# A change to a kernel

A Trainium2 kernel in raw Bass. Each change is traced through the code before it is run; then its result is given, and at the end why.

## The inputs

The reference program's inputs, by name, type and shape:

~~~text
x: float32 [32, 112, 256]
ctx_512: float32 [32, 375, 128]
L0_attn_W_in: float32 [768, 256]
L0_attn_W_out: float32 [256, 256]
L0_attn_W_g1: float32 [128, 256]
L0_attn_W_g2: float32 [256, 128]
L0_attn_ln_w: float32 [256]
L0_xattn_Wq: float32 [256, 256]
L0_xattn_bq: float32 [256]
L0_xattn_Wk: float32 [128, 256]
L0_xattn_bk: float32 [256]
L0_xattn_Wv: float32 [128, 256]
L0_xattn_bv: float32 [256]
L0_xattn_Wo: float32 [256, 256]
L0_xattn_bo: float32 [256]
L0_ffn_W1: float32 [1024, 256]
L0_ffn_b1: float32 [1024]
L0_ffn_W2: float32 [256, 1024]
L0_ffn_b2: float32 [256]
L0_ffn_scale: float32 []
~~~

## The kernel

This version passes the check below. Parts that the changes do not touch are left out, as marked.

~~~python
import numpy as np
import concourse.bass as bass
from concourse import mybir
from contextlib import ExitStack
F32 = mybir.dt.float32
BF16 = mybir.dt.bfloat16
I32 = mybir.dt.int32
ALU = mybir.AluOpType
ACT = mybir.ActivationFunctionType
AX = mybir.AxisListType
B, S, E = 32, 112, 256
D = 128
H = E // D
KE = E // 128
# ... lines 15 to 20 left out
LEFT = [[(0, 1, 112, 64, 63)], [(0, 2, 64, 32, 31)], [(0, 3, 32, 16, 15)], [(0, 7, 16, 8, 7)]]
# ... lines 22 to 24 left out
LEVELS = len(LEFT) + 1
LOG_MAX = 20.0
GATE_MAX = 40.0
SEG = 4
GT = 2 * S
GROUPS = B // 2
def tokens_of(run):
    first, blocks, stride, length, _ = run
    return [first + n * stride + i for n in range(blocks) for i in range(length)]
def constants():
    f = np.float32
    ident = np.eye(128, dtype=f)
    mask = np.zeros((S, LEVELS, S), np.int32)
    for n in range(LEVELS - 1):
# ... lines 39 to 46 left out
    mask[:, LEVELS - 1, :] = (s // BASE == t // BASE) & (s <= t)
    assert (mask.sum(1) == (s <= t)).all()
    masks = np.repeat(mask[:, :, None, :], SEG, axis=2).reshape(S, LEVELS * SEG * S)
# ... lines 50 to 61 left out
def after(eng, sem, value):
    if not isinstance(value, int) or value > 0:
        eng.wait_ge(sem, value)
def apart(eng, m):
    eng.sem_inc(m.passed, 1)
def there(g, n):
    return not isinstance(g, int) or 0 <= g < n
def steps(eng, first, lo, hi, last, step):
    for g in range(first, lo):
        step(g, g // 2, g % 2)
    with eng.Fori(0, (hi - lo) // 2) as i:
        for k in range(2):
            step(i * 2 + (lo + k), i + lo // 2, k)
    for g in range(hi, last):
        step(g, g // 2, g % 2)
def blocks(seg, run):
    first, n, stride, length, _ = run
    a = seg[:, :, first:first + length]
    return bass.AP(tensor=a.tensor, offset=a.offset, ap=[list(a.ap[0]), list(a.ap[1]), [stride, n], list(a.ap[2])])
def cuts(seg, run):
    _, n, stride, length, cut = run
    a = seg[:, :, cut:cut + 1]
    return bass.AP(tensor=a.tensor, offset=a.offset, ap=[list(a.ap[0]), list(a.ap[1]), [stride, n], [0, length]])
class Memory:
    pass
def gla_phase(nc, m, ctx, io):
    def sb(name, shape, dt=F32):
        return ctx.enter_context(nc.sbuf_tensor(name, shape, dt))
    def sem(name):
        return ctx.enter_context(nc.semaphore(name))
    W = SEG * S
    w_in = sb("w_in", [128, KE, 3 * E])
    w_out = sb("w_out", [128, KE, E])
    w_g1 = sb("w_g1", [128, KE, D])
    w_g2 = sb("w_g2", [128, E])
    ln_w = sb("ln_w", [128, KE])
    masks = sb("masks", [S, LEVELS, W], I32)
    keep = sb("keep", [128, W])
    xT = [sb(f"xT{k}", [128, KE, GT]) for k in range(2)]
    xr = [sb(f"xr{k}", [S, 2, E]) for k in range(2)]
    pre = sb("pre", [128, 2, W])
    ex = sb("ex", [128, 2, W])
    lp = sb("lp", [128, 2, W])
    sg = sb("sg", [128, 2, W])
    kk = sb("kk", [128, SEG, S])
    qq = sb("qq", [128, SEG, S])
    cum = sb("cum", [128, SEG, S])
    dist = sb("dist", [128, LEVELS, SEG, S])
    dec = sb("dec", [128, LEVELS + 1, SEG, S])
    kh = [sb(f"kh{k}", [128, LEVELS, SEG, S]) for k in range(2)]
    qh = [sb(f"qh{k}", [128, LEVELS, SEG, S]) for k in range(2)]
    aT = [sb(f"aT{k}", [S, W]) for k in range(2)]
    vv = [sb(f"vv{k}", [S, 2 * E]) for k in range(2)]
    g1 = sb("g1", [128, GT])
    gpre = sb("gpre", [S, 2 * E])
    gex = sb("gex", [S, 2 * E])
    gate = [sb(f"gate{k}", [S, 2 * E]) for k in range(2)]
    og = sb("og", [S, 2, E])
    on = sb("on", [S, 2, E])
    onT = sb("onT", [128, KE, GT])
    r1 = sb("r1", [S, 2, E])
    x1 = [sb(f"x1{k}", [S, 2, E]) for k in range(2)]
    st = sb("st", [S, 2, 2, 6])
    mv = sb("mv", [S, 2, 2, 2])
    lnv = sb("lnv", [S, 2, 2])
    rstd = sb("rstd", [S, 2, 2])
    names = ("w_here zeroed lnw_folded q_ps lg_ps v_ps g1_ps gate_ps a_ps o_ps onT_ps att_ps x1T_ps "
             "pre_lg pre_q e_done l_done f_done k_done q_done cum_done dist_done dec_done hats_done a_masked "
             "gpre_done gex_done glog_done gate_done v_sb g1_sb og_done st_done mv_done lnv_done rstd_done on_done "
             "onT_sb r1_done st2_done mv2_done lnv2_done rstd2_done x1_done x1T_sb x1_kept").split()
    s = {n: sem("g_" + n) for n in names}
    xT_in = [sem(f"g_xT_in{k}") for k in range(2)]
    xr_in = [sem(f"g_xr_in{k}") for k in range(2)]
    q_bank, lg_bank, v_bank, g1_bank, gate_bank, a0, a1, o_bank = m.bank
    a_bank = [a0, a1]
    N = GROUPS
    def seg(ap):
        return ap.rearrange("p (g s) -> p g s", g=SEG)
    with nc.Block() as block:
        @block.sync
        def _(sp):
            sp.dma_start(w_in[:, :, :], io["W_inT"].rearrange("(k p) n -> p k n", p=128)).then_inc(s["w_here"], 16)
            sp.dma_start(w_g1[:, :, :], io["W_g1T"].rearrange("(k p) n -> p k n", p=128)).then_inc(s["w_here"], 16)
            sp.dma_start(w_g2[:, :], io["W_g2T"]).then_inc(s["w_here"], 16)
            sp.dma_start(w_out[:, :, :], io["W_outT"].rearrange("(k p) n -> p k n", p=128)).then_inc(s["w_here"], 16)
            sp.dma_start(ln_w[:, :], io["ln_w"]).then_inc(s["w_here"], 16)
# ... lines 148 to 180 stand in the diff
                    after(pe, s["v_sb"], g + 1 if there(g, N) else N)
                    for e in range(KE):
                        for b in range(2):
                            mm = pe.transpose(v_bank[:, (e * 2 + b) * S:(e * 2 + b + 1) * S], x1[k][:, b, e * 128:(e + 1) * 128],
                                              m.ident[0:S, 0:S])
                    mm.then_inc(s["x1T_ps"], 1)
                if there(g, N):
                    pe.wait_ge(s["hats_done"], g + 1)
                    for l in range(LEVELS):
                        turn = g * LEVELS + l
                        after(pe, s["a_masked"], turn - 1)
                        for j in range(SEG):
                            mm = pe.matmul(a_bank[(k * LEVELS + l) % 2][0:S, j * S:(j + 1) * S], kh[k][:, l, j, :], qh[k][:, l, j, :],
                                           start=True, stop=True)
                        mm.then_inc(s["a_ps"], 1)
                if there(n, N):
                    after(pe, s["onT_sb"], n - 2)
                    for e in range(KE):
                        mm = pe.matmul(g1_bank[:, 0:GT], w_g1[:, e, :], xT[nk][:, e, :], start=(e == 0), stop=(e == KE - 1))
                    mm.then_inc(s["g1_ps"], 1)
                    after(pe, s["x1T_sb"], n - 2)
                    for b in range(2):
                        for e in range(KE):
                            mm = pe.matmul(v_bank[0:S, b * E:(b + 1) * E], xT[nk][:, e, b * S:(b + 1) * S], w_in[:, e, 0:E],
                                           start=(e == 0), stop=(e == KE - 1))
                    mm.then_inc(s["v_ps"], 1)
                    pe.wait_ge(s["g1_sb"], n + 1)
                    after(pe, s["r1_done"], n - 2)
                    for b in range(2):
                        mm = pe.matmul(gate_bank[0:S, b * E:(b + 1) * E], g1[:, b * S:(b + 1) * S], w_g2[:, :], start=True, stop=True)
                    mm.then_inc(s["gate_ps"], 1)
                if there(g - 1, N):
                    pe.wait_ge(s["on_done"], g)
                    for e in range(KE):
                        for b in range(2):
                            mm = pe.transpose(g1_bank[:, (e * 2 + b) * S:(e * 2 + b + 1) * S], on[:, b, e * 128:(e + 1) * 128],
                                              m.ident[0:S, 0:S])
                    mm.then_inc(s["onT_ps"], 1)
                if there(g, N):
                    pe.wait_ge(s["a_masked"], g * LEVELS + LEVELS)
                    pe.wait_ge(s["v_sb"], g + 1)
                    after(pe, s["og_done"], g)
                    for b in range(2):
                        for h in range(H):
                            j = h * 2 + b
                            c = b * E + h * D
                            mm = pe.matmul(o_bank[0:S, c:c + D], aT[k][:, j * S:(j + 1) * S], vv[k][:, c:c + D], start=True, stop=True)
                    mm.then_inc(s["o_ps"], 1)
                if there(g - 1, N):
                    pe.wait_ge(s["onT_sb"], g)
                    pe.wait_ge(s["gpre_done"], g + 2 if there(g + 1, N) else N)
                    for b in range(2):
                        for e in range(KE):
                            mm = pe.matmul(gate_bank[0:S, b * E:(b + 1) * E], onT[:, e, b * S:(b + 1) * S], w_out[:, e, :],
# ... lines 235 to 241 stand in the diff
                dve.memset(kh[k][:, :, :, :], 0.0)
                dve.memset(qh[k][:, :, :, :], 0.0)
                dve.memset(aT[k][:, :], 0.0)
            dve.memset(dist[:, :, :, :], 0.0).then_inc(s["zeroed"], 1)
            dve.wait_ge(s["w_here"], WTS)
            for e in range(KE):
                mul = dve.tensor_scalar(w_out[:, e, :], w_out[:, e, :], ln_w[:, e:e + 1], None, ALU.mult)
            mul.then_inc(s["lnw_folded"], 1)
# ... lines 250 to 261 stand in the diff
                    dve.tensor_tensor(og[:, :, :].rearrange("p b e -> p (b e)"), o_bank[0:S, :], gate[nk][:, :], ALU.mult).then_inc(s["og_done"], 1)
                    dve.wait_ge(s["og_done"], g)
                    for b in range(2):
                        bn = dve.bn_stats(st[:, 0, b, :], og[:, b, :])
                    bn.then_inc(s["st_done"], 1)
                    dve.wait_ge(s["st_done"], g)
                    apart(dve, m)
# ... lines 269 to 274 stand in the diff
                            dve.wait_ge(s["rstd_done"], g)
                            after(dve, s["onT_ps"], g - 1)
                            for b in range(2):
                                ts = dve.tensor_scalar(on[:, b, :], og[:, b, :], mv[:, 0, b, 0:1], rstd[:, 0, b:b + 1], ALU.subtract, ALU.mult)
                            ts.then_inc(s["on_done"], 1)
                        dve.wait_ge(s["a_ps"], g * LEVELS + l + 1)
                        after(dve, s["a_masked"], g * LEVELS + l)
                        if l == 0:
                            after(dve, s["o_ps"], g - 1)
                        apart(dve, m)
                        dve.copy_predicated(aT[k][:, :], masks[:, l, :], a_bank[(k * LEVELS + l) % 2][0:S, 0:W]).then_inc(s["a_masked"], 1)
                elif there(g - 1, N):
                    dve.wait_ge(s["rstd_done"], g)
                    after(dve, s["onT_ps"], g - 1)
# ... lines 289 to 304 stand in the diff
                        for run in RIGHT[l]:
# ... lines 306 to 311 stand in the diff
                if there(g - 1, N):
                    dve.wait_ge(s["att_ps"], g)
                    dve.wait_ge(xr_in[nk], nhalf_prev(g, half, k) * 16 + 16)
                    dve.tensor_tensor(r1[:, :, :].rearrange("p b e -> p (b e)"), gate_bank[0:S, :], xr[nk][:, :, :].rearrange("p b e -> p (b e)"), ALU.add).then_inc(s["r1_done"], 1)
                    dve.wait_ge(s["r1_done"], g)
                    for b in range(2):
                        bn = dve.bn_stats(st[:, 1, b, :], r1[:, b, :])
                    bn.then_inc(s["st2_done"], 1)
                    dve.wait_ge(s["st2_done"], g)
                    apart(dve, m)
                    for b in range(2):
                        bn = dve.bn_aggr(mv[:, 1, b, :], st[:, 1, b, :])
                    bn.then_inc(s["mv2_done"], 1)
                    dve.wait_ge(s["rstd2_done"], g)
                    after(dve, s["x1T_ps"], g - 2)
                    after(dve, s["x1_kept"], g - 2)
                    for b in range(2):
                        ts = dve.tensor_scalar(x1[nk][:, b, :], r1[:, b, :], mv[:, 1, b, 0:1], rstd[:, 1, b:b + 1], ALU.subtract, ALU.mult)
# ... lines 330 to 336 stand in the diff
            act.wait_ge(s["zeroed"], 1)
            def step(g, half, k):
                n, nk = g + 1, 1 - k
                if there(g - 1, N):
                    act.wait_ge(s["mv_done"], g)
                    act.activation(lnv[:, 0, :], mv[:, 0, :, 1], ACT.Ln, bias=m.eps[0:S, :]).then_inc(s["lnv_done"], 1)
# ... lines 343 to 358 stand in the diff
                    act.activation(m.x1T[:, :, bass.ds((g - 2) * GT, GT)], v_bank[:, 0:W].rearrange("p (k n) -> p k n", k=KE), ACT.Copy).then_inc(s["x1T_sb"], 1)
                if there(n, N):
                    act.wait_ge(s["g1_ps"], n + 1)
                    after(act, s["gate_ps"], n)
                    act.activation(g1[:, :], g1_bank[:, 0:GT], ACT.Copy).then_inc(s["g1_sb"], 1)
# ... lines 364 to 373 stand in the diff
                    act.activation(onT[:, :, :], g1_bank[:, 0:W].rearrange("p (k n) -> p k n", k=KE), ACT.Copy).then_inc(s["onT_sb"], 1)
                if there(n, N):
                    act.wait_ge(s["gpre_done"], n + 1)
                    act.activation(gex[:, :], gpre[:, :], ACT.Exp, scale=-1.0).then_inc(s["gex_done"], 1)
                    act.wait_ge(s["gex_done"], n + 1)
                    act.activation(gex[:, :], gex[:, :], ACT.Ln, bias=m.one[0:S, :]).then_inc(s["glog_done"], 1)
# ... lines 380 to 392 stand in the diff
            def step(g, half, k):
                n, nk = g + 1, 1 - k
# ... lines 395 to 413 stand in the diff
SHIFT_ROW = TERMS * DK
CHUNK = [0, 128, SC - 128]
CHUNKS = len(CHUNK)
UNITS = NH // 4
SLOTS = UNITS * CHUNKS
VW = DK + 1
PIECES = 6
PAIRS = B // 2
def attention_phase(nc, m, ctx, io):
    def sb(name, shape, dt=F32):
        return ctx.enter_context(nc.sbuf_tensor(name, shape, dt))
    def sem(name):
        return ctx.enter_context(nc.semaphore("a_" + name))
    W = 4 * S
    wk = sb("wk", [C, E])
    wv = sb("wv", [C, E])
    wq = sb("wq", [128, KE, E])
    wo = sb("wo", [128, UNITS, E])
    sel = sb("sel", [128, 128])
    vmask = sb("vmask", [128, CHUNKS])
    bk = sb("bk", [128, KE])
    bq = sb("bq", [128, KE])
    bqs = sb("bqs", [128, KE])
    idb = sb("idb", [128, 128], BF16)
    ctxK = sb("ctxK", [C, 2 * SC])
    ctxV = sb("ctxV", [C, 2 * SC])
    kf = sb("kf", [128, KE, 2 * SC])
    kr = sb("kr", [128, KE, 2 * SC])
    kp = sb("kp", [128, 3, KE, 2 * SC], BF16)
    qf = sb("qf", [128, KE, GT])
    qr = sb("qr", [128, KE, GT])
    qp = sb("qp", [128, 3, KE, GT], BF16)
    KS = [sb(f"KS{k}", [SHIFT_ROW + 1, NH, 2 * SC], BF16) for k in range(2)]
    QS = [sb(f"QS{k}", [SHIFT_ROW + 1, NH, GT], BF16) for k in range(2)]
    V = [sb(f"V{k}", [128, 2, CHUNKS, NH, VW]) for k in range(2)]
    RING = 3
    PT = [sb(f"PT{k}", [128, W]) for k in range(RING)]
    nm = sb("nm", [S, NH], BF16)
    mT = sb("mT", [NH, S], BF16)
    aT = sb("aT", [128, W])
    lz = sb("lz", [128, W])
    rz = sb("rz", [128, W])
    aN = sb("aN", [128, W])
    r2 = sb("r2", [S, E])
    x2 = [sb(f"x2{k}", [S, E]) for k in range(2)]
    st = sb("st_a", [S, 6])
    mv = sb("mv_a", [S, 2])
    lnv = sb("lnv_a", [S, 1])
    rstd = sb("rstd_a", [S, 1])
    kscr = nc.dram_tensor("k_parts", (PAIRS, 3, KE, 128, 2 * SC), BF16, kind="Internal").ap()
    qscr = nc.dram_tensor("q_parts", (PAIRS, 3, KE, 128, GT), BF16, kind="Internal").ap()
    names = ("w_here ready bq_scaled ctxK_in ctxV_in k_ps q_ps v_ps k_sb q_sb v_sb k1 k2r k2 k3 q1 q2r q2 q3 "
             "kscr_in qscr_in stack_in max_ps max_done mT_ps mT_sb st_ps pt_done pv_ps aT_done zb_ps lz_done rz_done "
             "aN_done wo_ps r2_done st_done mv_done lnv_done rstd_done x2_done x2T_ps x2T_sb x2_kept").split()
    s = {n: sem(n) for n in names}
    mrow_in = [sem(f"mrow_in{j}") for j in range(2)]
    lt_out = [sem(f"lt_out{j}") for j in range(2)]
    st_bank, mx_bank, pv_bank, pj_bank, misc = m.bank[0:2], m.bank[2:4], m.bank[4], m.bank[5:7], m.bank[7]
    N = PAIRS
    NW = 8 * 16
    def pieces(p, j):
        if j == 0:
            todo = [("k", p + 2, (t, b), t * 2 + b) for t in range(KE) for b in range(2)] + [("q", p + 2, t, t) for t in range(KE)]
        else:
            todo = [("v", p + 1, (b, c), b * CHUNKS + c) for b in range(2) for c in range(CHUNKS)]
        return {2 * i: x + ((i % 2),) for i, x in enumerate(todo)}
    COUNT = {"k": 4, "q": 2, "v": 6}
    with nc.Block() as block:
        @block.sync
        def _(sp):
            for dst, src in ((wk[:, :], io["Wk"]), (wv[:, :], io["Wv"]), (wq[:, :, :], io["Wq"].rearrange("(k p) n -> p k n", p=128)),
                             (wo[:, :, :], io["Wo_units"]), (sel[:, :], io["c_sel"]), (vmask[:, :], io["c_vmask"]),
                             (bk[:, :], io["bk"]), (bq[:, :], io["bq"])):
                sp.dma_start(dst, src).then_inc(s["w_here"], 16)
            def step(p, half, k):
                nk = 1 - k
                if there(p + 2, N):
                    after(sp, s["k_ps"], (p + 2) * 4)
                    apart(sp, m)
                    sp.dma_start(ctxK[:, :], io["ctxT"][:, bass.ds((p + 2) * 2 * SC, 2 * SC)]).then_inc(s["ctxK_in"], 16)
                if there(p + 1, N):
                    after(sp, s["st_ps"], p * 2 * SLOTS)
                    apart(sp, m)
                    sp.wait_ge(s["kscr_in"], (p + 2) * 32)
                    apart(sp, m)
                    sp.wait_ge(s["qscr_in"], (p + 2) * 16)
                    for t in range(TERMS):
                        rows = slice(t * DK, (t + 1) * DK)
                        apart(sp, m)
                        sp.dma_start(KS[nk][rows, :, :], kscr[bass.ds(p + 1, 1), K_PART[t]].rearrange("a t (h d) n -> d (a t h) n", d=DK)).then_inc(s["stack_in"], 16)
                        apart(sp, m)
                        sp.dma_start(QS[nk][rows, :, :], qscr[bass.ds(p + 1, 1), Q_PART[t]].rearrange("a t (h d) n -> d (a t h) n", d=DK)).then_inc(s["stack_in"], 16)
                    after(sp, s["v_ps"], (p + 1) * 6)
                    apart(sp, m)
                    sp.dma_start(ctxV[:, :], io["ctxT"][:, bass.ds((p + 1) * 2 * SC, 2 * SC)]).then_inc(s["ctxV_in"], 16)
                for j in range(2):
                    b = p * 2 + j - 1
                    if there(b, B):
                        sp.wait_ge(s["x2_done"], b + 1)
                        for part in range(2):
                            first = 1 + 2 * LR * part
                            apart(sp, m)
                            sp.dma_start(m.lt[part, bass.ds(b, 1)].rearrange("a t e -> t (a e)"), x2[1 - j][first:first + 2 * LR:2, :]).then_inc(lt_out[1 - j], 16)
                if there(p + 2, N):
                    for t in range(KE):
                        sp.wait_ge(s["k3"], (p + 2) * 2 + t + 1)
                        apart(sp, m)
                        sp.dma_start(kscr[bass.ds(p + 2, 1), :, t].rearrange("a c p n -> p (a c) n"), kp[:, :, t, :]).then_inc(s["kscr_in"], 16)
                    sp.wait_ge(s["q3"], p + 3)
                    apart(sp, m)
                    sp.dma_start(qscr[bass.ds(p + 2, 1)].rearrange("a c t p n -> p (a c t) n"), qp[:, :, :, :].rearrange("p c t n -> p (c t) n")).then_inc(s["qscr_in"], 16)
            steps(sp, -2, 2, N - 2, N + 1, step)
# ... lines 526 to 528 left out
        def _(pe):
            pe.wait_ge(s["w_here"], NW)
            pe.wait_ge(s["ready"], 1)
            def project(kind, q, args, i, turn, prior_sem, prior_value):
# ... lines 533 to 538 left out
                elif kind == "q":
                    for e in range(KE):
                        mm = pe.matmul(pj[:, 0:GT], wq[:, e, args * 128:(args + 1) * 128], m.x1T[:, e, bass.ds(q * GT, GT)], start=(e == 0), stop=(e == KE - 1))
                    mm.then_inc(s["q_ps"], 1)
                else:
                    b, c = args
                    pe.wait_ge(s["ctxV_in"], (q + 1) * 16)
                    pe.matmul(pj[:, 0:E], ctxV[:, b * SC + CHUNK[c]:b * SC + CHUNK[c] + 128], wv[:, :], start=True, stop=True).then_inc(s["v_ps"], 1)
            def weigh(b, k, j, slot):
# ... lines 548 to 550 left out
                if slot == 0:
                    pe.wait_ge(s["v_sb"], (b + 1) * 3)
# ... lines 553 to 557 left out
            def step(p, half, k):
                nk = 1 - k
                for j in range(2):
                    b = p * 2 + j
                    work = pieces(p, j)
                    for slot in range(SLOTS):
# ... lines 564 to 574 left out
                        if there(b - 1, B) and slot == 0:
                            weigh(b - 1, k if j else nk, 1 - j, SLOTS - 1)
                        elif there(b, B) and slot:
                            weigh(b, k, j, slot - 1)
                        if there(b + 1, B) and slot < NH // 2:
                            kk, jj = (k, 1) if j == 0 else (nk, 0)
                            if slot == 0 and j == 1:
                                pe.wait_ge(s["stack_in"], (p + 2) * TERMS * 2 * 16)
                            for h in (2 * slot, 2 * slot + 1):
                                after(pe, s["max_done"], (b + 1) * NH + h - 1)
                                pe.matmul(mx_bank[h % 2][0:S, 0:SC], QS[kk][0:SHIFT_ROW, h, jj * S:(jj + 1) * S],
                                          KS[kk][0:SHIFT_ROW, h, jj * SC:(jj + 1) * SC], start=True, stop=True).then_inc(s["max_ps"], 1)
# ... lines 587 to 590 left out
                        if there(b - 1, B):
                            if slot == 1:
# ... lines 593 to 595 left out
                                pe.matmul(misc[:, 0:W], sel[:, :], aT[:, :], start=True, stop=True).then_inc(s["zb_ps"], 1)
# ... lines 597 to 612 left out
            def last_piece(p, j, slot):
                i = slot // 2
                if j == 0:
                    if i < 2:
                        return s["v_sb"], (p + 1) * 6 - 1 + i
# ... lines 618 to 620 left out
                if i < 2:
                    return s["q_sb"], (min(p + 2, N - 1) if isinstance(p, int) else p + 2) * 2 + i + 1
                return s["v_sb"], (p + 1) * 6 + i - 1
            steps(pe, -2, 2, N - 2, N + 1, step)
        @block.vector
        def _(dve):
# ... lines 627 to 629 left out
            for k in range(2):
                dve.memset(KS[k][SHIFT_ROW:SHIFT_ROW + 1, :, :], 1.0)
                for j in range(2):
                    for c in range(CHUNKS):
                        dve.tensor_scalar(V[k][:, j, c, :, DK], V[k][:, j, c, :, DK], 0.0, vmask[:, c:c + 1], ALU.mult, ALU.add) if False else \
                            dve.tensor_copy(V[k][:, j, c, :, DK:DK + 1], vmask[:, c:c + 1].to_broadcast([128, NH, 1]))
            dve.tensor_scalar(bqs[:, :], bq[:, :], DK ** -0.5, None, ALU.mult).then_inc(s["ready"], 1)
            def step(p, half, k):
                for j in range(2):
                    b = p * 2 + j
                    for slot in range(SLOTS):
# ... lines 641 to 646 left out
                        if there(b - 1, B):
                            if slot == 4:
                                dve.wait_ge(s["rz_done"], b)
                                after(dve, s["wo_ps"], b - 1)
                                dve.tensor_tensor(aN[:, :], aT[:, :], rz[:, :], ALU.mult).then_inc(s["aN_done"], 1)
                            if slot == 6:
                                dve.wait_ge(s["wo_ps"], b)
                                dve.tensor_tensor(r2[:, :], misc[0:S, 0:E], m.xres[:, bass.ds(b - 1, 1), :].rearrange("p a e -> p (a e)"), ALU.add).then_inc(s["r2_done"], 1)
# ... lines 655 to 657 left out
                                apart(dve, m)
                                dve.bn_aggr(mv[:, :], st[:, :]).then_inc(s["mv_done"], 1)
                            if slot == 8:
# ... lines 661 to 663 left out
                                if there(b - 3, B):
                                    dve.wait_ge(lt_out[1 - j], ((b - 1) // 2 if isinstance(b, int) else p + j - 1) * 32)
                                dve.tensor_scalar(x2[1 - j][:, :], r2[:, :], mv[:, 0:1], rstd[:, 0:1], ALU.subtract, ALU.mult).then_inc(s["x2_done"], 1)
            steps(dve, -2, 2, N - 2, N + 1, step)
        @block.scalar
        def _(act):
# ... lines 670 to 672 left out
            def step(p, half, k):
                nk = 1 - k
                for j in range(2):
                    b = p * 2 + j
                    work = pieces(p, j)
                    for slot in range(SLOTS):
                        if there(b, B):
# ... lines 680 to 682 left out
                            act.activation(PT[(j * SLOTS + slot) % RING][:, :], st_bank[slot % 2][:, 0:W], ACT.Exp).then_inc(s["pt_done"], 1)
                        if there(b - 1, B):
                            if slot == 0:
                                act.wait_ge(s["pv_ps"], b * SLOTS)
                                after(act, s["aN_done"], b - 1)
                                act.activation(aT[:, :], pv_bank[:, 0:W], ACT.Copy).then_inc(s["aT_done"], 1)
                            if slot == 2:
                                act.wait_ge(s["zb_ps"], b)
                                act.activation(lz[:, :], misc[:, 0:W], ACT.Ln).then_inc(s["lz_done"], 1)
                                act.wait_ge(s["lz_done"], b)
                                after(act, s["aN_done"], b - 1)
                                act.activation(rz[:, :], lz[:, :], ACT.Exp, scale=-1.0).then_inc(s["rz_done"], 1)
                            if slot == 7:
# ... lines 696 to 699 left out
                                act.activation(rstd[:, :], lnv[:, :], ACT.Exp, scale=-0.5).then_inc(s["rstd_done"], 1)
                            if slot == 10 and not there(b, B):
                                pass
                        if there(b + 1, B) and slot == 9:
                            jj, kk = (1, k) if j == 0 else (0, nk)
# ... lines 705 to 709 left out
                            act.dma_start(QS[kk][SHIFT_ROW:SHIFT_ROW + 1, :, jj * S:(jj + 1) * S], mT[:, :]).then_inc(mrow_in[jj], 16)
                        if there(b - 1, B) and slot == 11:
                            act.wait_ge(s["x2T_ps"], b)
                            act.activation(m.x1T[:, :, bass.ds((b - 1) * S, S)], misc[:, 0:2 * S].rearrange("p (k n) -> p k n", k=KE), ACT.Copy).then_inc(s["x2T_sb"], 1)
                        if slot in work and there(work[slot][1], N):
# ... lines 715 to 721 left out
                            elif kind == "q":
                                after(act, s["q3"], q)
                                act.activation(qf[:, args, :], pj[:, 0:GT], ACT.Identity, bias=bqs[:, args:args + 1], scale=DK ** -0.5).then_inc(s["q_sb"], 1)
                            else:
                                bb, c = args
                                after(act, s["pv_ps"], (q - 1) * 2 * SLOTS)
                                act.activation(V[nk][:, bb, c, :, 0:DK], pj[:, 0:E].rearrange("p (h d) -> p h d", h=NH), ACT.Identity, scale=vmask[:, c:c + 1]).then_inc(s["v_sb"], 1)
            steps(act, -2, 2, N - 2, N + 1, step)
        @block.gpsimd
        def _(pool):
            def split(whole, rest, parts, first, second_rest, second, third, n):
                apart(pool, m)
                pool.tensor_scalar(parts[0], whole, 1.0, None, ALU.mult).then_inc(first, 1)
# ... lines 735 to 737 left out
                apart(pool, m)
                pool.tensor_scalar(parts[1], rest, 1.0, None, ALU.mult).then_inc(second, 1)
                pool.wait_ge(second, n)
                pool.tensor_tensor(parts[2], rest, parts[1], ALU.subtract).then_inc(third, 1)
            def step(p, half, k):
# ... lines 743 to 751 left out
                for j in range(2):
                    b = p * 2 + j - 1
                    if there(b, B):
                        pool.wait_ge(s["x2_done"], b + 1)
                        pool.tensor_tensor(m.xres[:, bass.ds(b, 1), :].rearrange("p a e -> p (a e)"), x2[1 - j][:, :], m.b2_rows[:, :], ALU.add).then_inc(s["x2_kept"], 1)
            steps(pool, -2, 2, N - 2, N + 1, step)
# ... lines 758 to 762 left out
def ffn_phase(nc, m, ctx, io):
# ... lines 764 to 771 left out
    scale = sb("scale", [128, 1])
# ... lines 773 to 793 left out
    N = FGROUPS
    NW = 6 * 16
    def steps1(eng, step):
        for g in range(-1, 1):
            step(g)
        with eng.Fori(1, N - 1) as g:
            step(g)
        for g in range(N - 1, N + 1):
            step(g)
    with nc.Block() as block:
        @block.sync
        def _(sp):
            for dst, src in ((w1[:, :, :], io["W1T"].rearrange("(k p) n -> p k n", p=128)), (w2[:, :, :], io["W2T"].rearrange("(k p) n -> p k n", p=128)),
                             (b1[:, :], io["b1"]), (scale[:, :], io["scale"]), (own_batch[:, :], io["c_own_batch"]),
                             (own_rows[:, :, :], io["c_own_rows"])):
                sp.dma_start(dst, src).then_inc(s["w_here"], 16)
            sp.wait_ge(s["zeroed"], 1)
            def step(g):
                if there(g + 1, N):
                    n = g + 1
                    after(sp, s["h_ps"], n * TILES)
                    for i in range(LR):
                        apart(sp, m)
                        sp.dma_start(even1[i:R:LR, i, :], m.lt[0, bass.ds(n * FB, FB), i, :]).then_inc(s["even1_in"], 16)
                    after(sp, s["spread_done"], n)
                    for r in range(LR):
                        apart(sp, m)
                        sp.dma_start(even2[32 * r:32 * r + R, :], m.lt[1, bass.ds(n * FB, FB), :, :].rearrange("b i e -> (b i) e")).then_inc(s["even2_in"], 16)
                if there(g - 1, N):
                    sp.wait_ge(s["x3_done"], g)
                    apart(sp, m)
                    sp.dma_start(io["out"][bass.ds((g - 1) * FB, FB), :, :].rearrange("b s e -> s b e"), x3[:, :, :]).then_inc(s["out_done"], 16)
            steps1(sp, step)
            sp.wait_ge(s["out_done"], N * 16)
        @block.tensor
        def _(pe):
            pe.wait_ge(s["w_here"], NW)
            pe.wait_ge(s["zeroed"], 1)
            def step(g):
                if there(g, N):
                    pe.wait_ge(s["cm_done"], g + 1)
                    pe.wait_ge(s["even1_in"], (g + 1) * LR * 16)
                    for t in range(TILES):
                        after(pe, s["gelu_done"], g * TILES + t + 1 - len(h_bank))
                        out = h_bank[t % len(h_bank)][:, 0:FT]
                        for e in range(KE):
                            pe.matmul(out, w1[:, e, t * 128:(t + 1) * 128], m.x1T[:, e, bass.ds(g * FT, FT)], start=(e == 0), stop=False)
                        pe.matmul(out, even1[:, t // 2, (t % 2) * 128:(t % 2 + 1) * 128], cm[:, :], start=False, stop=True).then_inc(s["h_ps"], 1)
                if there(g + 1, N):
                    pe.wait_ge(s["odd1_done"], g + 2)
                    for e in range(KE):
                        mm = pe.matmul(c_bank[0:R, 0:FT], odd1[:, e, :, :].rearrange("p b i -> p (b i)"), m.x1T[:, e, bass.ds((g + 1) * FT, FT)],
# ... lines 846 to 868 left out
            steps1(pe, step)
        @block.vector
        def _(dve):
# ... lines 872 to 878 left out
            def step(g):
                if there(g - 1, N):
                    after(dve, s["x3_done"], g - 1)
                    for y in range(2):
                        dve.wait_ge(s["y_ps"], (g - 1) * 2 + y + 1)
                        dve.tensor_tensor(r3[:, 2 * y:2 * y + 2, :], y_bank[y][0:S, :].rearrange("p (b e) -> p b e", b=2),
                                          m.xres[:, bass.ds((g - 1) * FB + 2 * y, 2), :], ALU.add).then_inc(s["r3_done"], 1)
# ... lines 886 to 890 left out
                    apart(dve, m)
# ... lines 892 to 894 left out
                if there(g, N):
                    dve.wait_ge(s["even2_in"], (g + 1) * LR * 16)
                    for r in range(LR):
                        rows = slice(32 * r, 32 * r + R)
                        a = even2[rows, r:E:LR]
                        src = bass.AP(tensor=a.tensor, offset=a.offset, ap=[list(a.ap[0]), [0, LR], list(a.ap[1])])
                        tt = dve.tensor_tensor(spread2[rows, :, :], src, own_rows[rows, :, :], ALU.mult)
                    tt.then_inc(s["spread_done"], 1)
                if there(g + 1, N):
                    dve.wait_ge(s["c_ps"], g + 2)
                    dve.scalar_tensor_tensor(cm[0:R, :], c_bank[0:R, 0:FT], scale[0:R, 0:1], own_batch[0:R, :], ALU.mult, ALU.mult).then_inc(s["cm_done"], 1)
                if there(g, N):
                    dve.wait_ge(s["t_ps"], g + 1)
                    dve.scalar_tensor_tensor(tm[:, :], t_bank[:, 0:FT], scale[:, 0:1], own_batch[:, :], ALU.mult, ALU.mult).then_inc(s["tm_done"], 1)
                if there(g - 1, N):
                    dve.wait_ge(s["rstd_done"], g)
                    after(dve, s["out_done"], (g - 1) * 16)
                    for b in range(FB):
                        ts = dve.tensor_scalar(x3[:, b, :], r3[:, b, :], mv[:, b, 0:1], rstd[:, b:b + 1], ALU.subtract, ALU.mult)
                    ts.then_inc(s["x3_done"], 1)
            steps1(dve, step)
        @block.scalar
        def _(act):
            act.wait_ge(s["w_here"], NW)
            def odd(n, first):
                a = m.x1T[:, :, bass.ds(n * FT, FT)].rearrange("p k (b s) -> p k b s", b=FB)
                return a[:, :, :, first:first + 2 * LR:2]
            def step(g):
# ... lines 923 to 941 left out
                if there(g - 1, N):
# ... lines 943 to 947 left out
                    act.activation(rstd[:, :], lnv[:, :], ACT.Exp, scale=-0.5).then_inc(s["rstd_done"], 1)
            steps1(act, step)
def setup_phase(nc, m, ctx, io):
    def sb(name, shape, dt=F32):
        return ctx.enter_context(nc.sbuf_tensor(name, shape, dt))
    with ExitStack() as own:
# ... lines 954 to 964 left out
        with nc.Block() as block:
            @block.sync
            def _(sp):
                sp.dma_start(m.ident[:, :], io["c_ident"]).then_inc(here, 16)
                sp.dma_start(wo[:, :, :], io["Wo"].rearrange("(k p) n -> p k n", p=128)).then_inc(here, 16)
                sp.dma_start(bv[:, :], io["bv"]).then_inc(here, 16)
                sp.dma_start(row[0:1, 0:E], io["bo"].rearrange("(a n) -> a n", a=1)).then_inc(here, 16)
                sp.dma_start(row[0:1, E:2 * E], io["b2"].rearrange("(a n) -> a n", a=1)).then_inc(here, 16)
            @block.vector
            def _(dve):
# ... lines 975 to 979 left out
                for e in range(KE):
                    ts = dve.tensor_scalar(bvs[:, e, :], ones[:, :], bv[:, e:e + 1], None, ALU.mult)
# ... lines 982 to 995 left out
def program(nc, io):
    with ExitStack() as ctx:
        m = Memory()
        m.bank = [ctx.enter_context(nc.psum_tensor(f"bank{i}", [128, 512], F32)) for i in range(8)]
# ... lines 1000 to 1007 left out
        setup_phase(nc, m, ctx, io)
        with ExitStack() as own:
            gla_phase(nc, m, own, io)
        with ExitStack() as own:
            attention_phase(nc, m, own, io)
        with ExitStack() as own:
            ffn_phase(nc, m, own, io)
def laid_out(inputs):
    a = {k: np.asarray(v) for k, v in inputs.items()}
    out = {
        "x": a["x"],
        "xT": a["x"].reshape(B * S, KE, 128).transpose(1, 2, 0),
# ... lines 1020 to 1025 left out
    out.update({
        "W1T": a["L0_ffn_W1"].T, "W2T": a["L0_ffn_W2"].T, "b1": a["L0_ffn_b1"].reshape(TILES, 128).T,
        "scale": np.broadcast_to(a["L0_ffn_scale"], (128, 1)),
# ... lines 1029 to 1033 left out
def kernel(**inputs):
# ... lines 1035 to 1038 left out
    io = {k: nc.dram_tensor("in_" + k, v.shape, mybir.dt.from_np(v.dtype), kind="ExternalInput").ap() for k, v in arrays.items()}
    io["out"] = nc.dram_tensor("out", (B, S, E), F32, kind="ExternalOutput").ap()
    program(nc, io)
    r = run_bass_kernel_spmd(nc, [{"in_" + k: v for k, v in arrays.items()}], core_ids=[0])
    return r.results[0]["out"]
~~~

## The check

Each version is built for the chip and then run in the instruction-level simulator with its race detector on. The run must end, and the outputs must be finite and agree with the reference within bounds. A version can fail by a data race, a semaphore race, a deadlock, NaN or inf, wrong values, a read of memory that it has not written, or a refusal by the build. The simulator fills memory that was never written with NaN and refuses most reads of bytes that still belong to an earlier tile.

## Change 1, to the kernel above

~~~diff
--- before.py
+++ after.py
@@ -148,33 +148,34 @@
             sp.dma_start(masks[:, :, :], io["c_masks"].rearrange("p (l n) -> p l n", l=LEVELS)).then_inc(s["w_here"], 16)
             sp.dma_start(keep[:, :], io["c_keep"]).then_inc(s["w_here"], 16)
             def step(g, half, k):
+                if there(g + 2, N):
+                    after(sp, s["v_ps"], g + 1)
+                    apart(sp, m)
+                    sp.dma_start(xT[k][:, :, :], io["xT"][:, :, bass.ds((g + 2) * GT, GT)].rearrange("k p n -> p k n")).then_inc(xT_in[k], 16)
                 if there(g, N):
-                    after(sp, s["v_ps"], g - 1)
-                    apart(sp, m)
-                    sp.dma_start(xT[k][:, :, :], io["xT"][:, :, bass.ds(g * GT, GT)].rearrange("k p n -> p k n")).then_inc(xT_in[k], 16)
                     after(sp, s["r1_done"], g - 1)
                     apart(sp, m)
                     sp.dma_start(xr[k][:, :, :], io["x"][bass.ds(g * 2, 2), :, :].rearrange("b s e -> s b e")).then_inc(xr_in[k], 16)
-            steps(sp, 0, 2, N, N, step)
+            steps(sp, -2, 2, N - 2, N, step)
         WTS = 7 * 16
         @block.tensor
         def _(pe):
             pe.wait_ge(s["w_here"], WTS)
             def step(g, half, k):
-                n, nk, nhalf = g + 1, 1 - k, (half + k) if not isinstance(g, int) else (g + 1) // 2
-                if there(n, N):
-                    pe.wait_ge(xT_in[nk], nhalf * 16 + 16)
-                    after(pe, s["pre_lg"], n)
+                n, nk = g + 1, 1 - k
+                if there(g + 2, N):
+                    pe.wait_ge(xT_in[k], half * 16 + 32)
+                    after(pe, s["pre_lg"], g + 2)
                     for h in range(H):
                         for e in range(KE):
                             mm = pe.matmul(lg_bank[:, h * GT:(h + 1) * GT], w_in[:, e, 2 * E + h * D:2 * E + (h + 1) * D],
-                                           xT[nk][:, e, :], start=(e == 0), stop=(e == KE - 1))
+                                           xT[k][:, e, :], start=(e == 0), stop=(e == KE - 1))
                     mm.then_inc(s["lg_ps"], 1)
-                    after(pe, s["q_done"], n)
+                    after(pe, s["q_done"], g + 2)
                     for h in range(H):
                         for e in range(KE):
                             mm = pe.matmul(q_bank[:, h * GT:(h + 1) * GT], w_in[:, e, E + h * D:E + (h + 1) * D],
-                                           xT[nk][:, e, :], start=(e == 0), stop=(e == KE - 1))
+                                           xT[k][:, e, :], start=(e == 0), stop=(e == KE - 1))
                     mm.then_inc(s["q_ps"], 1)
                 if there(g - 2, N):
                     pe.wait_ge(s["x1_done"], g - 1)
@@ -235,7 +236,7 @@
                                            start=(e == 0), stop=(e == KE - 1))
                     mm.then_inc(s["att_ps"], 1)
             pe.wait_ge(s["lnw_folded"], 1)
-            steps(pe, -1, 2, N - 2, N + 2, step)
+            steps(pe, -2, 2, N - 2, N + 2, step)
         @block.vector
         def _(dve):
             for k in range(2):
@@ -250,12 +251,6 @@
             dve.wait_ge(s["zeroed"], 1)
             def step(g, half, k):
                 n, nk = g + 1, 1 - k
-                if there(n, N):
-                    dve.wait_ge(s["lg_ps"], n + 1)
-                    after(dve, s["e_done"], n)
-                    dve.tensor_scalar(pre[:, 0, :], lg_bank[:, 0:W], -LOG_MAX, None, ALU.max).then_inc(s["pre_lg"], 1)
-                    dve.wait_ge(s["q_ps"], n + 1)
-                    dve.tensor_scalar(pre[:, 1, :], q_bank[:, 0:W], -GATE_MAX, None, ALU.max).then_inc(s["pre_q"], 1)
                 if there(g - 1, N):
                     dve.wait_ge(s["o_ps"], g)
                     dve.wait_ge(s["gate_done"], g)
@@ -269,6 +264,13 @@
                     for b in range(2):
                         bn = dve.bn_aggr(mv[:, 0, b, :], st[:, 0, b, :])
                     bn.then_inc(s["mv_done"], 1)
+                f = g + 2
+                if there(f, N):
+                    dve.wait_ge(s["lg_ps"], f + 1)
+                    after(dve, s["e_done"], f)
+                    dve.tensor_scalar(pre[:, 0, :], lg_bank[:, 0:W], -LOG_MAX, None, ALU.max).then_inc(s["pre_lg"], 1)
+                    dve.wait_ge(s["q_ps"], f + 1)
+                    dve.tensor_scalar(pre[:, 1, :], q_bank[:, 0:W], -GATE_MAX, None, ALU.max).then_inc(s["pre_q"], 1)
                 if there(g, N):
                     for l in range(LEVELS):
                         if l == 2 and there(g - 1, N):
@@ -289,16 +291,16 @@
                     for b in range(2):
                         ts = dve.tensor_scalar(on[:, b, :], og[:, b, :], mv[:, 0, b, 0:1], rstd[:, 0, b:b + 1], ALU.subtract, ALU.mult)
                     ts.then_inc(s["on_done"], 1)
-                if there(n, N):
-                    dve.wait_ge(s["l_done"], n + 1)
-                    after(dve, s["dist_done"], n)
+                if there(f, N):
+                    dve.wait_ge(s["l_done"], f + 1)
+                    after(dve, s["dist_done"], f)
                     dve.tensor_tensor_scan(cum[:, :, :].rearrange("p g s -> p (g s)"), keep[:, :], lp[:, 0, :], 0.0, ALU.mult, ALU.add).then_inc(s["cum_done"], 1)
-                    dve.wait_ge(s["f_done"], n + 1)
-                    after(dve, s["hats_done"], n)
+                    dve.wait_ge(s["f_done"], f + 1)
+                    after(dve, s["hats_done"], f)
                     dve.tensor_scalar(kk[:, :, :].rearrange("p g s -> p (g s)"), sg[:, 0, :], -1.0, 1.0, ALU.mult, ALU.add).then_inc(s["k_done"], 1)
                     dve.tensor_tensor(qq[:, :, :].rearrange("p g s -> p (g s)"), q_bank[:, 0:W], sg[:, 1, :], ALU.mult).then_inc(s["q_done"], 1)
-                    dve.wait_ge(s["cum_done"], n + 1)
-                    after(dve, s["dec_done"], n)
+                    dve.wait_ge(s["cum_done"], f + 1)
+                    after(dve, s["dec_done"], f)
                     for l in range(LEVELS - 1):
                         for run in LEFT[l]:
                             dve.tensor_tensor(blocks(dist[:, l], run), cuts(cum, run), blocks(cum, run), ALU.subtract)
@@ -306,6 +308,7 @@
                             dve.tensor_tensor(blocks(dist[:, l], run), blocks(cum, run), cuts(cum, run), ALU.subtract)
                     run = (0, S // BASE, BASE, BASE, BASE_CUT)
                     dve.tensor_tensor(blocks(dist[:, LEVELS - 1], run), blocks(cum, run), cuts(cum, run), ALU.subtract).then_inc(s["dist_done"], 1)
+                if there(n, N):
                     dve.wait_ge(s["gate_ps"], n + 1)
                     after(dve, s["gex_done"], n)
                     dve.tensor_scalar(gpre[:, :], gate_bank[0:S, :], -GATE_MAX, None, ALU.max).then_inc(s["gpre_done"], 1)
@@ -330,7 +333,7 @@
                     ts.then_inc(s["x1_done"], 1)
             def nhalf_prev(g, half, k):
                 return (g - 1) // 2 if isinstance(g, int) else half + (k - 1)
-            steps(dve, -1, 2, N - 2, N + 2, step)
+            steps(dve, -2, 2, N - 2, N + 2, step)
         @block.scalar
         def _(act):
             act.preload_act_table_set(LOG_EXP)
@@ -343,16 +346,17 @@
                     act.wait_ge(s["lnv_done"], g)
                     after(act, s["on_done"], g - 1)
                     act.activation(rstd[:, 0, :], lnv[:, 0, :], ACT.Exp, scale=-0.5).then_inc(s["rstd_done"], 1)
-                if there(n, N):
-                    act.wait_ge(s["pre_lg"], n + 1)
-                    act.wait_ge(s["pre_q"], n + 1)
+                f = g + 2
+                if there(f, N):
+                    act.wait_ge(s["pre_lg"], f + 1)
+                    act.wait_ge(s["pre_q"], f + 1)
                     act.activation(ex[:, :, :], pre[:, :, :], ACT.Exp, scale=-1.0).then_inc(s["e_done"], 1)
-                    act.wait_ge(s["e_done"], n + 1)
-                    after(act, s["cum_done"], n)
+                    act.wait_ge(s["e_done"], f + 1)
+                    after(act, s["cum_done"], f)
                     act.activation(lp[:, :, :], ex[:, :, :], ACT.Ln, bias=m.one[:, :]).then_inc(s["l_done"], 1)
-                    act.wait_ge(s["l_done"], n + 1)
-                    after(act, s["k_done"], n)
-                    after(act, s["q_done"], n)
+                    act.wait_ge(s["l_done"], f + 1)
+                    after(act, s["k_done"], f)
+                    after(act, s["q_done"], f)
                     act.activation(sg[:, :, :], lp[:, :, :], ACT.Exp, scale=-1.0).then_inc(s["f_done"], 1)
                 if there(g - 2, N):
                     act.wait_ge(s["x1T_ps"], g - 1)
@@ -364,10 +368,6 @@
                     act.wait_ge(s["v_ps"], n + 1)
                     after(act, s["o_ps"], n - 1)
                     act.activation(vv[nk][:, :], v_bank[0:S, :], ACT.Copy).then_inc(s["v_sb"], 1)
-                    act.wait_ge(s["dist_done"], n + 1)
-                    after(act, s["hats_done"], n)
-                    act.activation(dec[:, 0:LEVELS, :, :], dist[:, :, :, :], ACT.Exp, scale=-1.0)
-                    act.activation(dec[:, LEVELS, :, :], dist[:, LEVELS - 1, :, :], ACT.Exp).then_inc(s["dec_done"], 1)
                 if there(g - 1, N):
                     act.wait_ge(s["onT_ps"], g)
                     after(act, s["att_ps"], g - 1)
@@ -380,13 +380,18 @@
                     act.wait_ge(s["glog_done"], n + 1)
                     after(act, s["og_done"], n - 1)
                     act.activation(gate[nk][:, :], gex[:, :], ACT.Exp, scale=-1.0).then_inc(s["gate_done"], 1)
+                if there(f, N):
+                    act.wait_ge(s["dist_done"], f + 1)
+                    after(act, s["hats_done"], f)
+                    act.activation(dec[:, 0:LEVELS, :, :], dist[:, :, :, :], ACT.Exp, scale=-1.0)
+                    act.activation(dec[:, LEVELS, :, :], dist[:, LEVELS - 1, :, :], ACT.Exp).then_inc(s["dec_done"], 1)
                 if there(g - 1, N):
                     act.wait_ge(s["mv2_done"], g)
                     act.activation(lnv[:, 1, :], mv[:, 1, :, 1], ACT.Ln, bias=m.eps[0:S, :]).then_inc(s["lnv2_done"], 1)
                     act.wait_ge(s["lnv2_done"], g)
                     after(act, s["x1_done"], g - 1)
                     act.activation(rstd[:, 1, :], lnv[:, 1, :], ACT.Exp, scale=-0.5).then_inc(s["rstd2_done"], 1)
-            steps(act, -1, 2, N - 2, N + 2, step)
+            steps(act, -2, 2, N - 2, N + 2, step)
         @block.gpsimd
         def _(pool):
             pool.wait_ge(s["zeroed"], 1)
@@ -395,19 +400,20 @@
                 if there(g - 2, N):
                     pool.wait_ge(s["x1_done"], g - 1)
                     pool.tensor_tensor(m.xres[:, bass.ds((g - 2) * 2, 2), :], x1[k][:, :, :], m.bo_rows[:, :, :], ALU.add).then_inc(s["x1_kept"], 1)
-                if there(n, N):
-                    pool.wait_ge(s["dec_done"], n + 1)
-                    pool.wait_ge(s["k_done"], n + 1)
-                    pool.wait_ge(s["q_done"], n + 1)
-                    after(pool, s["a_ps"], (n - 1) * LEVELS)
+                f = g + 2
+                if there(f, N):
+                    pool.wait_ge(s["dec_done"], f + 1)
+                    pool.wait_ge(s["k_done"], f + 1)
+                    pool.wait_ge(s["q_done"], f + 1)
+                    after(pool, s["a_ps"], (f - 1) * LEVELS)
                     for l in range(LEVELS - 1):
                         for run in LEFT[l]:
-                            pool.tensor_tensor(blocks(kh[nk][:, l], run), blocks(kk, run), blocks(dec[:, l], run), ALU.mult)
+                            pool.tensor_tensor(blocks(kh[k][:, l], run), blocks(kk, run), blocks(dec[:, l], run), ALU.mult)
                         for run in RIGHT[l]:
-                            pool.tensor_tensor(blocks(qh[nk][:, l], run), blocks(qq, run), blocks(dec[:, l], run), ALU.mult)
-                    pool.tensor_tensor(qh[nk][:, LEVELS - 1], qq[:, :, :], dec[:, LEVELS - 1], ALU.mult)
-                    pool.tensor_tensor(kh[nk][:, LEVELS - 1], kk[:, :, :], dec[:, LEVELS], ALU.mult).then_inc(s["hats_done"], 1)
-            steps(pool, -1, 2, N - 2, N + 2, step)
+                            pool.tensor_tensor(blocks(qh[k][:, l], run), blocks(qq, run), blocks(dec[:, l], run), ALU.mult)
+                    pool.tensor_tensor(qh[k][:, LEVELS - 1], qq[:, :, :], dec[:, LEVELS - 1], ALU.mult)
+                    pool.tensor_tensor(kh[k][:, LEVELS - 1], kk[:, :, :], dec[:, LEVELS], ALU.mult).then_inc(s["hats_done"], 1)
+            steps(pool, -2, 2, N - 2, N + 2, step)
 K_PART = [0, 0, 1, 1, 0, 2]
 Q_PART = [0, 1, 0, 1, 2, 0]
 TERMS = len(K_PART)
~~~

### Trace

1. Hunks in order.
 - SP: the `xT[k]` load moves from group g to g+2, waiting `v_ps` g+1. `xr[k]` stays at g. Range becomes -2, 2, N-2, N.
 - PE: the `lg_bank` and `q_bank` matmuls take group g+2 from `xT[k]`; the `xT_in[k]` value, `pre_lg` and `q_done` waits shift; `nhalf` goes. Range starts at -2.
 - DVE: `pre` moves behind `bn_aggr` and, with `cum`, `kk`, `qq`, `dist`, uses f = g+2; `gpre` stays at n = g+1.
 - ACT: `ex`, `lp`, `sg` use f; `dec` uses f and moves behind the gate.
 - Pool: `kh[k]`, `qh[k]` use f. Three ranges start at -2.

2. Trip numbers. N = 16, so `steps(eng, -2, 2, N - 2, ...)` gives static -2..1, a loop of (14-2)/2 = 6 trips covering g = 2..13, then static 14 onward. Is every `there` on a symbolic g really true? The lowest use is g-2 = 0 and the highest g+2 = 15. Both are inside 0..15. The DRAM slice `bass.ds((g + 2) * GT, GT)` ends at 16*224 = B*S. Python gives -2//2 = -1 with k = 0, and -1//2 = -1 with k = 1. Group f = g+2 has the parity of g, so k is its slot.

3. `xT_in[k]` values. PE waits `half * 16 + 32`: g = -2 gives 16 on slot 0, g = -1 gives 16 on slot 1, g = 0 gives 32, g = 13 (half 6) gives 128 for f = 15, the eighth load of slot 1. These match the loads. Can the next load of a slot add to the count while PE still waits for the earlier one? The SP load of g+2 stands behind `v_ps` g+1, and the v matmul of group g follows on PE the wait for group g's load, taken at step g-2. At most one load per slot is outstanding with respect to that wait.

4. Overwriting of `xT[k]`. Group g has four readers: lg and q at PE step g-2, g1 and v at step g-1 through `xT[nk]`. The Trainium skill's TensorE page says matmuls complete in program order, and v is last of them. `v_ps` at g+1 means v of group g finished, so all four have. At step g, g1 and v read `xT[nk]` of group g+1 with no wait of their own; PE waited for that slot at step g-1 (`xT_in[k]` there). In the tail, g = 14 reads group 15, awaited at g = 13. Closed.

5. `xr`. Group g loads after `r1_done` g-1, which is group g-2, the previous user of the slot. DVE step g reads group g-1 with an unchanged count. SP now has a `v_ps` g+1 wait ahead of it. That v is issued at PE step g-1, and `xr` of group g is needed only at DVE step g+1. No reversal.

6. `lg_bank` and `q_bank`. At step g PE waits `pre_lg` g+2, that is groups up to g+1 read, and `q_done` g+2, so `qq` of group g+1 has read the bank. The other q_bank reader, `pre[:, 1]` of group g+1, finished before that: `qq` waits `f_done`, ACT's chain to it starts at `pre_q`. So no PE write meets a DVE read in either bank.

7. Front buffers, one set each.
 - `pre` f waits `e_done` f: ex of f-1 has read both halves.
 - `ex` f comes on ACT after the wait `l_done` of f-1.
 - `lp` f waits `cum_done` f, and sg of f-1, the other reader, precedes `k_done` f through `f_done`; but lp is written before the `k_done` wait. Is the sg read of `lp` finished then? It is an earlier instruction on the same engine, and PSUM page of the Trainium skill calls the ScalarE queue strict FIFO. More firmly, ACT's later `dec` of f-1 waited `dist_done` f, which DVE raises after its own `f_done` wait for f-1. That closes it with semaphores.
 - `sg` f waits `k_done` f and `q_done` f, both readers of f-1.
 - `kk` and `qq` f wait `hats_done` f, so pool finished with f-1.
 - `cum` f waits `dist_done` f. `dist` f waits `dec_done` f. `dec` f waits `hats_done` f.

8. `kh[k]`, `qh[k]`. Pool at step g writes group g+2 in the slot of group g. It waits `a_ps` (f-1)*LEVELS = (g+1)*LEVELS, all levels of group g. With LEVELS = 5 and g = 0, that is 5: group 0's five groups of matmuls. PE step g reads `kh[k]` after `hats_done` g+1, produced at pool step g-2. At g = -2 and -1 the values are 0·5 - 5 and 0, skipped, the slots still holding only the memset, behind `zeroed`. Consistent.

9. Is there a cycle in the new order? Take step g.
 - PE lg f needs SP's load (v of group g, step g-1) and `pre_lg` from DVE step g-1.
 - DVE first does `og` of g-1, which needs PE step g-1's `o_ps` and ACT step g-2's gate; then `pre` f from PE's lg and q, PE's first work of the step.
 - DVE masks group g: PE's a matmuls need `hats_done` from pool step g-2 and x1T transposes before them need `x1_done` from DVE step g-1 and `v_sb` from ACT step g-1. The l == 2 block needs `rstd_done`, ACT's first work of the step.
 - DVE `cum`, `kk`, `qq` need ACT's lp and sg, which need only `pre` and step g-1 values; `hats_done` f comes from pool step g-1, whose `dec` came from ACT step g-1. `dist` needs that `dec` too.

10. Second half of the step. ACT goes x1T (PE start of step), g1 n, vv n, onT, gate n, then `dec` f. PE's g1 and v follow the a matmuls; the gate matmul needs `g1_sb` and `r1_done` of group g-2. `gpre` n follows `dist` f on DVE and needs `gate_ps`, which does not depend on `dist` f. ACT's onT needs PE's `onT_ps`, behind `on_done` and the gate matmul only. `att` needs `gpre_done` g+2 and `onT_sb`. `dec` f then needs `dist_done` f+1, already earlier on DVE than `gpre`. DVE's `rstd2_done` wait follows `dec` f on ACT, and besides that `dist_done`, `dec` waits only on pool step g-1. Every edge goes forward; no cycle.

11. Ends. At g = -2 only the front runs, group 0; `hats_done` 1 comes from pool step -2. At g = -1, f = 1 and n = 0: gate reads `gate_done` later, `gate_ps` 1 is raised in this same step. At g = 14, 15 the f blocks drop out and nothing waits for group 16: `gpre_done` uses N when g+1 is absent, `v_sb` likewise. Front counts finish at 16 each.

12. Names and operands. `f` is defined before each use in DVE, ACT and pool; PE's step no longer names `nhalf` in its visible body. Shapes and engines are as before; PSUM is read by DVE and ACT only, and no tile is added. The hunk keeps `apart` ahead of each DMA. DVE's moved `pre` follows `bn_aggr`, sharing no operand.

13. Weighing. No fault was found. The riskiest new access is pool's write of group g+2 into `kh[k]` while PE may still read group g; `after(pool, s["a_ps"], (f - 1) * LEVELS)` closes it. Next is the early `xT[k]` load, closed by `after(sp, s["v_ps"], g + 1)`. Forecast: the version passes.

Verdict before the run: it passes the check (chance of passing: 90 in 100).

### Result

The version failed with a data race.

~~~text
PsumBankConflict: PSUM bank conflict (core 0): PE WRITE(bank2) and the earlier Activation READ(bank2) both use PSUM bank 2, partitions 0-31, and nothing orders them: the earlier instruction is Activation instruction #10 and engine PE is only synchronized with Activation instructions through #9.
Prior Instruction I-1196 : ACT Activation wait:S[g_v_ps]>=1 out=[dt.float32@vv0_set:[[512, 112], [1, 512]]] in=[dt.float32@bank2_set:[[512, 112], [1, 512]], 0, 1, 0] func=ActivationFunctionType.Copy  update:S[g_v_sb]++1
Current Instruction I-243 :  PE Matmult out=[dt.float32@bank2_set:[[512, 112], [1, 256]]] in=[dt.float32@w_in_set:[[1536, 128], [1, 256]], dt.float32@xT1_set:[[448, 128], [1, 112]]] start_tensor_calc=True stop_tensor_calc=False tile_size=(128, 128) tile_position=(0, 0) 
~~~

## Trying a fix

The message sets ACT's copy of group 0 out of `v_bank` (bank2) into `vv0`, Activation #10, raising `g_v_sb`, against PE's v matmul of group 1 from `xT1`; PE is synchronized only through #9. That matmul runs at g = 0, where `after(pe, s["x1T_sb"], n - 2)` has value -1 and emits nothing, and the `v_sb` wait before the transposes starts at g = 2. The old order was indirect: `hats_done` g+1 followed `dec` of group g, which ACT issued after `vv` of group g. Change 1 moved `dec` to f, so `dec` of group g now ends ACT step g-2, before that `vv` at step g-1. Steps 0 and 1 are open. A wait for `v_sb` n placed at the v matmul covers both steps.

~~~diff
--- before.py
+++ after.py
@@ -201,4 +201,5 @@
                     mm.then_inc(s["g1_ps"], 1)
                     after(pe, s["x1T_sb"], n - 2)
+                    after(pe, s["v_sb"], n)
                     for b in range(2):
                         for e in range(KE):
~~~

Count n means ACT has copied groups 0 to n-1, so group n meets no pending read of bank2. The wait is skipped at n = 0 and repeats a satisfied one from g = 2. ACT raises it at step g-1 from work that needs nothing of PE's step g, so no cycle forms. The `g1_bank` and `gate_bank` reuses keep orders through `g1_sb` and `a_masked`. A second dependency lost with `dec` remains the main risk. Chance of passing: 88 in 100.

The patched version passed the check.

The run confirms that PE's wait for the copies out of `v_bank` closes the race; the patched version was not run on a chip. The patch cures the fault and gives up no part of the change. "Steps 0 and 1 are open" is half wrong: at g = 1 the last a matmuls wait for `a_masked` 8, behind DVE's `rstd_done` 1, which ACT raises after copying group 1. "Ends ACT step g-2" holds only for groups 0 to 2: from group 3 on, the `lnv2_done` and `rstd2_done` activations follow `dec` there, still ahead of the copy at step g-1.

## Why change 1 failed

By the Trainium skill's PSUM page, a TensorE write and a ScalarE read in one bank and quadrant at once raise `PSUM_COLLISION`, and colliding reads return wrong data. On a chip the copied values can therefore be wrong if the two overlap (not run). Before the change pool's `dec_done` wait carried ACT's earlier copy into `hats_done`, so PE needed no wait of its own there.

The trace in hindsight. No step asked who frees `v_bank`. Step 6 tested only `lg_bank` and `q_bank`, and step 13 ranked `kh[k]` and `xT[k]` as riskiest. Step 4 followed `v_ps` for the reads of `xT[k]` but never turned to the bank that the v matmul writes.

Step 10 listed ACT's order as vv n, then "`dec` f", yet used it only to look for a cycle. The unexamined assumption was that a wait left in place, `pe.wait_ge(s["hats_done"], g + 1)`, still carried what it had carried. Listing PE's waits before the v matmul in the first steps, with what each implies about ACT, would have exposed the gap. The trip numbers of step 2 and the load counts of step 3 hold, and the patched version ran to its end, as steps 9 and 10 argued for the order without a cycle.

To carry over. When a producer moves a pipeline step earlier, list what its semaphore used to imply about earlier instructions on the same engine, and recheck each PSUM bank and SBUF buffer relying on that, above all in first trips where explicit waits are skipped.
